# Moving the first expert tile's weight copy, bias scaling and Sigmoid warm-up into the ends of the two routing phases, plus a TensorE run-up before the expert phase

A Trainium2 kernel in raw Bass, reviewed for correctness before it was run.

## The reference

~~~python
import numpy as np
import jax
import jax.numpy as jnp
def _softmax(x, axis=-1):
    return jax.nn.softmax(x, axis=axis)
def _gelu(x):
    return jax.nn.gelu(x, approximate=True)
def _silu(x):
    return jax.nn.silu(x)
def _sigmoid(x):
    return jax.nn.sigmoid(x)
def _layernorm(x, axis=-1, eps=1e-05):
    m = jnp.mean(x, axis=axis, keepdims=True)
    v = jnp.var(x, axis=axis, keepdims=True)
    return (x - m) / jnp.sqrt(v + eps)
def _scatter_add(tgt, idx, src, axis=0):
    return tgt.at[idx].add(src)
def _segment_sum(src, seg, n):
    return jax.ops.segment_sum(src, seg, n)
kernel_name = 'mk_macaron_d1_jaxref_r8_068b1b'
def setup_inputs(seed: int=0):
    np.random.seed(seed)
    _w = jnp.asarray
    def _L0_attn_setup():
        import jax, jax.numpy as jnp
        import numpy as np
        HEADS = 16
        PHI = (1.0 + np.sqrt(5.0)) / 2.0
        def phi_bias(L):
            pos = jnp.arange(L, dtype=jnp.float32) * PHI % 1.0
            dist = jnp.abs(pos[:, None] - pos[None, :])
            return jnp.log(jnp.exp(-dist) + 1e-08)
        key = jax.random.key(seed)
        k1, k2, k3, k4 = jax.random.split(key, 4)
        B, L, D = (2, 256, 128)
        x = jax.random.normal(k1, (B, L, D), dtype=jnp.float32)
        w_qkv = jax.random.normal(k2, (D, 3 * D), dtype=jnp.float32) * D ** (-0.5)
        w_proj = jax.random.normal(k3, (D, D), dtype=jnp.float32) * D ** (-0.5)
        b_proj = jax.random.normal(k4, (D,), dtype=jnp.float32) * 0.01
        return {'x': x, 'w_qkv': w_qkv, 'w_proj': w_proj, 'b_proj': b_proj}
    _L0_attn_in = _L0_attn_setup()
    def _L0_ffn_setup():
        import jax, jax.numpy as jnp
        import numpy as np
        DIM = 128
        HIDDEN = 512
        E = 8
        B, S = (2, 512)
        key = jax.random.key(seed)
        ks = jax.random.split(key, 8)
        sd = 1.0 / np.sqrt(DIM)
        sh = 1.0 / np.sqrt(HIDDEN)
        return {'x': jax.random.normal(ks[0], (B, S, DIM), dtype=jnp.float32), 'router_w': jax.random.uniform(ks[1], (DIM, E), jnp.float32, -sd, sd), 'router_b': jax.random.uniform(ks[2], (E,), jnp.float32, -sd, sd), 'w1': jax.random.uniform(ks[3], (E, DIM, 2 * HIDDEN), jnp.float32, -sd, sd), 'b1': jax.random.uniform(ks[4], (E, 2 * HIDDEN), jnp.float32, -sd, sd), 'w2': jax.random.uniform(ks[5], (E, HIDDEN, DIM), jnp.float32, -sh, sh), 'b2': jax.random.uniform(ks[6], (E, DIM), jnp.float32, -sh, sh)}
    _L0_ffn_in = _L0_ffn_setup()
    _d = {'L0_attn_x': _L0_attn_in['x'], 'L0_attn_w_qkv': _L0_attn_in['w_qkv'], 'L0_attn_w_proj': _L0_attn_in['w_proj'], 'L0_attn_b_proj': _L0_attn_in['b_proj'], 'L0_ffn_router_w': _L0_ffn_in['router_w'], 'L0_ffn_router_b': _L0_ffn_in['router_b'], 'L0_ffn_w1': _L0_ffn_in['w1'], 'L0_ffn_b1': _L0_ffn_in['b1'], 'L0_ffn_w2': _L0_ffn_in['w2'], 'L0_ffn_b2': _L0_ffn_in['b2']}
    _x0 = _d['L0_attn_x']
    _d['L0_attn_x'] = jax.random.normal(jax.random.fold_in(jax.random.key(seed), 1), (4, 1024, 128), dtype=_x0.dtype)
    del _x0
    return _d
def reference(L0_attn_x, L0_attn_w_qkv, L0_attn_w_proj, L0_attn_b_proj, L0_ffn_router_w, L0_ffn_router_b, L0_ffn_w1, L0_ffn_b1, L0_ffn_w2, L0_ffn_b2):
    def _L0_attn_ref(x, w_qkv, w_proj, b_proj):
        import jax, jax.numpy as jnp
        import numpy as np
        HEADS = 16
        PHI = (1.0 + np.sqrt(5.0)) / 2.0
        def phi_bias(L):
            pos = jnp.arange(L, dtype=jnp.float32) * PHI % 1.0
            dist = jnp.abs(pos[:, None] - pos[None, :])
            return jnp.log(jnp.exp(-dist) + 1e-08)
        B, L, D = x.shape
        H = HEADS
        Dh = D // H
        scale = Dh ** (-0.5)
        qkv = (x @ w_qkv).reshape(B, L, 3, H, Dh)
        q = jnp.transpose(qkv[:, :, 0], (0, 2, 1, 3))
        k = jnp.transpose(qkv[:, :, 1], (0, 2, 1, 3))
        v = jnp.transpose(qkv[:, :, 2], (0, 2, 1, 3))
        attn = jnp.einsum('bhid,bhjd->bhij', q, k) * scale
        attn = attn + phi_bias(L)[None, None]
        attn = jax.nn.softmax(attn, axis=-1)
        out = jnp.einsum('bhij,bhjd->bhid', attn, v)
        out = jnp.transpose(out, (0, 2, 1, 3)).reshape(B, L, D)
        return out @ w_proj + b_proj
    def _L0_ffn_ref(x, router_w, router_b, w1, b1, w2, b2):
        import jax, jax.numpy as jnp
        import numpy as np
        DIM = 128
        HIDDEN = 512
        E = 8
        B, S = (2, 512)
        logits = jnp.einsum('bsd,de->bse', x, router_w) + router_b
        probs = jax.nn.softmax(logits, axis=-1)
        top1 = jnp.argmax(probs, axis=-1)
        out = jnp.zeros_like(x)
        for i in range(E):
            h = jnp.einsum('bsd,df->bsf', x, w1[i]) + b1[i]
            a, g = jnp.split(h, 2, axis=-1)
            y = jnp.einsum('bsh,hd->bsd', a * jax.nn.sigmoid(g), w2[i]) + b2[i]
            out = out + jnp.where((top1 == i)[..., None], y, 0.0)
        return out
    x = L0_attn_x
    x = x + 0.5 * _L0_ffn_ref(_layernorm(x, axis=-1), L0_ffn_router_w, L0_ffn_router_b, L0_ffn_w1, L0_ffn_b1, L0_ffn_w2, L0_ffn_b2)
    x = x + _L0_attn_ref(_layernorm(x, axis=-1), L0_attn_w_qkv, L0_attn_w_proj, L0_attn_b_proj)
    x = x + 0.5 * _L0_ffn_ref(_layernorm(x, axis=-1), L0_ffn_router_w, L0_ffn_router_b, L0_ffn_w1, L0_ffn_b1, L0_ffn_w2, L0_ffn_b2)
    return x
_drawn_inputs = setup_inputs
def setup_inputs(seed=0):
    import zlib
    import numpy as np
    out = dict(_drawn_inputs(seed))
    spreads = {}
    factors = {'L0_attn_b_proj': 3.85, 'L0_ffn_b1': 3.219}
    for name, (base, spread) in spreads.items():
        noise = np.random.default_rng([zlib.crc32(name.encode()), seed]).standard_normal(out[name].shape)
        drawn = base * np.exp(spread * noise) if base else spread * noise
        out[name] = jnp.asarray(drawn.astype(out[name].dtype))
    for name, factor in factors.items():
        out[name] = (out[name] * factor).astype(out[name].dtype)
    return out
~~~

## The kernel before

This version passed the check below.

Parts that the change does not touch are left out, as marked.

~~~python
from contextlib import ExitStack
import concourse.bass as bass
from concourse import mybir
P = 128
D = 128
B, L = 4, 1024
NTOK = B * L
NT = NTOK // P
HEADS, DH = 16, 8
NHEAD = B * HEADS
E, HID = 8, 512
ET = NT + E - 1
REGION = NTOK + P
SPARE = E - 1
ROW = 2 * D + 1
W1 = 2 * HID + 2 * HID // P
KT = L // P
HALF = 512
QUART = 256
VW = DH + 1
COMBO = 9 * DH
BIAS0, BIASN = COMBO, 6 * KT
MAX0 = BIAS0 + BIASN
TROWS = MAX0 + 2
SLOTS = 5
PARTS = "mhl", "hml"
STORES = 4
SROWS = 4 * DH
DIMSTEP = HEADS * 2 * L
SLOTSTEP = DH * DIMSTEP
BATCHSTEP = SLOTS * SLOTSTEP
PBLK = L
AHEAD = 5
LEAD = 2
XBUF = 4
NBUF = 4
LN_EPS = 1e-5
ALU = mybir.AluOpType
ACT = mybir.ActivationFunctionType
AX = mybir.AxisListType
F32 = mybir.dt.float32
BF16 = mybir.dt.bfloat16
I32 = mybir.dt.int32
C_ID, C_TRI, C_ONE, C_IOTA, C_BASE, C_CARRY, C_TOK, C_TILE = 0, 128, 256, 384, 392, 400, 440, 472
C_BASES = C_TILE + ET
C_PART = C_BASES + E
C_DIAG = C_PART + 1
C_END = C_DIAG + KT * P
class Mem:
    def __init__(self, nc, ctx):
        self.nc, self.ctx = nc, ctx
    def sb(self, name, shape, dt=F32):
        return self.ctx.enter_context(self.nc.sbuf_tensor(name, shape, dt))
    def ps(self, name, shape, dt=F32):
        return self.ctx.enter_context(self.nc.psum_tensor(name, shape, dt))
    def sem(self, name):
        return self.ctx.enter_context(self.nc.semaphore(name))
def scatter_group(nc, pool, d, g, n):
    row = ROW
    for t in range(4 * n, 4 * n + 4):
        pool.indirect_dma_start(
            out=d.sorted[g.turn], out_offset=bass.IndirectOffsetOnAxis(ap=g.pos[:, t:t + 1], axis=0),
            in_=g.rows[:, t * row:(t + 1) * row], in_offset=None).then_inc(g.s_put, 16)
def load_rows(sp, d, g, tag, n, row):
    sp.dma_start(g.xs[:, n, :], d.sorted[tag][bass.ds(row, P), :]).then_inc(g.s_xs[n], 16)
def tile_row_of(sp, g, i):
    return sp.value_load(g.trow[0:1, bass.ds(i, 1)], min_val=0, max_val=E * REGION + (SPARE - 1) * P)
def load_first_rows(sp, d, g, tag):
    sp.wait_ge(g.s_plan, 1)
    rows = [tile_row_of(sp, g, n) for n in range(XBUF - 1)]
    sp.wait_ge(g.s_spare[tag], 16)
    sp.wait_ge(g.s_put, 16 * NT)
    for n, row in enumerate(rows):
# ... lines 74 to 83 left out
def fill_regions(sp, d, turn, done):
    to = bass.AP(tensor=d.sorted[turn].tensor, offset=0, ap=[[ROW, P], [REGION * ROW, E], [1, ROW]])
    rows = bass.AP(tensor=d.padding.tensor, offset=0, ap=[[ROW, P], [P * ROW, E], [1, ROW]])
    sp.dma_start(to, rows).then_inc(done, 16)
def fill_spare(sp, d, turn, done):
    sp.dma_start(d.sorted[turn][E * REGION:, :], d.padding[E * P:, :]).then_inc(done, 16)
def plan_tiles(nc, dve, g, p):
# ... lines 91 to 101 left out
    nc.vector.tensor_scalar(p.whole[:], p.whole[:], 7, 7, ALU.logical_shift_right,
                            ALU.logical_shift_left)
    nc.vector.tensor_scalar(p.gap[:], p.gap[:], float(REGION), None, ALU.add)
    dve.drain()
    nc.vector.tensor_copy(p.pad[:], p.whole[:])
    dve.drain()
    nc.vector.tensor_tensor_scan(p.end[:], g.const[:, C_ONE:C_ONE + E], p.pad[:], 0.0, ALU.mult, ALU.add)
    nc.vector.tensor_scalar(p.step[:], p.pad[:], -1.0, float(REGION), ALU.mult, ALU.add)
    dve.drain()
    nc.vector.tensor_tensor(p.before[:], p.end[:].unsqueeze(1).to_broadcast([P, ET, E]),
                            tile_row.unsqueeze(2).to_broadcast([P, ET, E]), ALU.is_le)
    dve.drain()
    nc.vector.tensor_reduce(p.eidf[:], p.before[:], AX.X, ALU.add)
    nc.vector.tensor_tensor(p.below[:], p.before[:], p.gap[:].unsqueeze(1).to_broadcast([P, ET, E]), ALU.mult)
    dve.drain()
    nc.vector.tensor_scalar(g.eid[:], p.eidf[0:1, :], float(E - 1), None, ALU.min)
    nc.vector.tensor_tensor(p.before[:], p.before[:], p.step[:].unsqueeze(1).to_broadcast([P, ET, E]),
                            ALU.mult)
    nc.vector.tensor_reduce(p.limit[:], p.below[:], AX.X, ALU.add)
    dve.drain()
    nc.vector.tensor_reduce(p.rows[:], p.before[:], AX.X, ALU.add)
    nc.vector.tensor_scalar(p.limit[:], p.limit[:], p.top[:, 0:1], None, ALU.add)
    dve.drain()
    nc.vector.tensor_tensor(p.rows[:], p.rows[:], tile_row, ALU.add)
    dve.drain()
    nc.vector.tensor_tensor(g.trow[:], p.rows[0:1, :], p.limit[0:1, :], ALU.min).then_inc(g.s_plan, 1)
    nc.vector.tensor_tensor(g.twice[:], p.rows[:], p.limit[:], ALU.subtract)
    dve.drain()
    nc.vector.tensor_scalar(g.twice[:], g.twice[:], g.const[:, C_PART:C_PART + 1], float(NTOK), ALU.is_gt,
                            ALU.mult)
def phase_first(nc, d, g):
    groups = NT // 4
    with ExitStack() as ctx:
        m = Mem(nc, ctx)
        def sem(name):
            return m.sem(f"s_{name}_first")
        def sb(name, shape, dt=F32):
            return m.sb(f"{name}_first", shape, dt)
        def banks(name):
            return [m.ps(f"{name}{s}_first", [P, HALF]) for s in range(2)]
        stats, mv = sb("stats", [P, 2, 4, 6]), sb("mv", [P, 2, 4, 2])
        var, std, rstd = (sb(n, [P, 2, 4]) for n in ("var", "std", "rstd"))
        xT = sb("xT", [P, 2, HALF])
        psT = banks("psT")
        s_var, s_std, s_xn, s_tp, s_xT, s_used = (
            sem(n) for n in ("var", "std", "xn", "tp", "xT", "used"))
        xn, xt = g.xn, g.xt
        s_src = [sem(f"src{n}") for n in range(groups)]
        psL = banks("psL")
        logit, eq, row = (sb(n, [P, 2, 4, E]) for n in ("logit", "eq", "row"))
        hot, upto = sb("hot", [P, 2, E, 5]), sb("upto", [P, 2, E, 5])
        best, pick, posf = (sb(n, [P, 2, 4]) for n in ("best", "pick", "posf"))
        s_upto, s_rank, s_read, s_pos = sem("upto"), sem("rank"), sem("read"), sem("pos")
        plan = Plan(m, "first", psL[groups % 2])
        s_small = sem("small")
        block = ctx.enter_context(nc.Block(no_gpsimd_drain=True))
        def cols(n):
            return slice(n * HALF, (n + 1) * HALF)
        def live(n):
            return 0 <= n < groups
        @block.sync
        def _(sp):
            for n in range(groups):
                sp.dma_start(xt[:, 4 * n:4 * n + 4, :], d.x[:, cols(n)].rearrange("p (j d) -> p j d", d=D))\
                    .then_inc(s_src[n], 16)
# ... lines 167 to 172 left out
            fill_spare(sp, d, "a", g.s_spare["a"])
            sp.dma_start(g.w1, d.w1).then_inc(g.s_w, 16)
            sp.dma_start(g.w2, d.w2).then_inc(g.s_w, 16)
            sp.dma_start(g.b2, d.b2.partition_broadcast(P)).then_inc(g.s_w, 16)
            sp.dma_start(g.const[:, C_DIAG:], d.const[:, C_DIAG:]).then_inc(g.s_later, 16)
            sp.dma_start(g.wqkv[:], d.w_qkv).then_inc(g.s_later, 16)
# ... lines 179 to 191 left out
        def _(dve):
# ... lines 193 to 200 left out
            for t in range(-2, groups + 1):
# ... lines 202 to 215 left out
                if place:
                    dve.wait_ge(s_rank, t)
                    nc.vector.tensor_tensor(row[:, o], hot[:, o, :, 1:5].rearrange("p e j -> p j e"),
                                            psL[o][:, 4 * E:8 * E].rearrange("p (j e) -> p j e", e=E),
                                            ALU.mult).then_inc(s_read, 1)
                dve.drain()
                if choose:
# ... lines 223 to 236 left out
                if choose:
                    nc.vector.tensor_tensor(eq[:, s], eq[:, s], iota, ALU.mult)
                if live(fresh):
                    for j in range(4):
                        nc.vector.bn_aggr(mv[:, s, j, :], stats[:, s, j, :])
                dve.drain()
                if live(fresh):
                    nc.vector.tensor_scalar(var[:, s, :], mv[:, s, :, 1], LN_EPS, None, ALU.add)\
                        .then_inc(s_var, 1)
                if choose:
# ... lines 247 to 253 left out
                    nc.vector.tensor_tensor_scan(
                        upto[:, s].rearrange("p e j -> p (e j)"), g.const[:, C_CARRY:C_CARRY + 5 * E],
                        hot[:, s].rearrange("p e j -> p (e j)"), 0.0, ALU.mult, ALU.add)\
                        .then_inc(s_upto, 1)
                if live(fresh):
                    dve.wait_ge(s_std, fresh + 1)
                    nc.vector.reciprocal(rstd[:, s, :], std[:, s, :])
                    dve.drain()
            plan_tiles(nc, dve, g, plan)
        @block.tensor
        def _(pe):
            pe.wait_ge(s_small, 3 * 16)
            def turn(n):
                s = n % 2
                pe.wait_ge(s_xn, n + 1)
                if n >= 2:
                    pe.wait_ge(s_xT, n - 1)
                for j in range(4):
                    last = nc.tensor.transpose(psT[s][:, j * D:(j + 1) * D], xn[:, 4 * n + j, 0:D], g.ident)
                last.then_inc(s_tp, 1)
            def use(n):
# ... lines 275 to 278 left out
                for j in range(4):
                    last = nc.tensor.matmul(psL[s][:, j * E:(j + 1) * E], xT[:, s, j * D:(j + 1) * D],
                                            g.wr[:], start=True, stop=True)
                last.then_inc(s_used, 1)
            def rank(n):
# ... lines 284 to 286 left out
                nc.tensor.matmul(out, g.const[:, C_TRI:C_TRI + P],
                                 hot[:, s, :, 1:5].rearrange("p e j -> p j e"), start=True, stop=False)
                nc.tensor.matmul(out, g.const[:, C_ONE:C_ONE + P],
                                 upto[:, s, :, 0:4].rearrange("p e j -> p j e"), start=False,
                                 stop=True).then_inc(s_rank, 1)
                if n == groups - 1:
                    nc.tensor.matmul(psL[1 - s][:, 0:E], g.const[:, C_ONE:C_ONE + P], upto[:, s, :, 4],
                                     start=True, stop=True).then_inc(plan.s_cnt, 1)
            for t in range(-2, groups):
                if live(t + 1):
                    turn(t + 1)
                    use(t + 1)
                if live(t):
                    rank(t)
        @block.scalar
        def _(act):
            for t in range(-2, groups + 1):
                n, s = t + 1, (t + 1) % 2
                if live(n):
                    act.wait_ge(s_tp, n + 1)
                    if n >= 2:
                        act.wait_ge(s_used, n - 1)
                    nc.scalar.copy(xT[:, s, :], psT[s][:]).then_inc(s_xT, 1)
                n, s = t + 2, t % 2
                if live(n):
                    act.wait_ge(s_var, n + 1)
                    nc.scalar.activation(std[:, s, :], var[:, s, :], ACT.Sqrt).then_inc(s_std, 1)
def phase_attend(nc, d, g):
    groups = NT // 4
    with ExitStack() as ctx:
        m = Mem(nc, ctx)
        def banks(name):
            return [m.ps(f"{name}{s}_attend", [P, HALF]) for s in range(2)]
        stats, mv = m.sb("stats_attend", [P, 2, 4, 6]), m.sb("mv_attend", [P, 2, 4, 2])
        var, std, rstd = (m.sb(f"{n}_attend", [P, 2, 4]) for n in ("var", "std", "rstd"))
        xn, xT = m.sb("xn_attend", [P, 2, HALF]), m.sb("xT_attend", [P, 2, HALF])
        g.part = part = g.big[:, 2 * KT * PBLK - groups * 2 * 3 * HALF // 2:].bitcast(BF16)\
            .rearrange("p (n z a c) -> p n z a c", n=groups, z=2, a=3)
        minus = m.sb("minus", [P, P], BF16)
        psT, psV = m.ps("psT_attend", [P, HALF]), m.ps("psV_attend", [P, HALF])
        psM = m.ps("psM_attend", [P, 2, HALF])
        ORDER = [0, 4, 1, 5, 2]
# ... lines 329 to 334 left out
        s_s, s_max = g.s_s, g.s_max
        block = ctx.enter_context(nc.Block(no_gpsimd_drain=True))
        x = g.xt
        def cols(n):
# ... lines 339 to 369 left out
        def _(dve):
            nc.vector.tensor_scalar(minus[:], g.ident, -1.0, None, ALU.mult).then_inc(s_prep, 1)
            nc.vector.tensor_scalar(g.wqkv[:, 0:D], g.wqkv[:, 0:D], float(DH) ** -0.5, None, ALU.mult)\
                .then_inc(s_prep, 1)
            def maximum(n):
                dve.wait_ge(s_s, n + 1)
                nc.vector.tensor_reduce(g.nmax[0][:, ORDER[n]:ORDER[n] + 1], psM[:], AX.XY, ALU.max,
                                        negate=True).then_inc(s_max, 1)
            for t in range(-2, groups):
                n, s = t + 1, (t + 1) % 2
# ... lines 380 to 418 left out
        def _(pe):
            pe.wait_ge(s_prep, 2)
            def project(n, z):
# ... lines 422 to 426 left out
                nc.tensor.matmul(psQ[z][s][:], g.wqkv[:, z * D:(z + 1) * D], xT[:, s, :],
                                 start=True, stop=True).then_inc(s_qk, 1)
            def score(n):
                qt, u = ORDER[n], 2 * (n % 2)
# ... lines 431 to 480 left out
        def _(act):
            for t in range(-2, groups):
                n, s = t + 1, (t + 1) % 2
                if live(n):
                    act.wait_ge(s_tp, n + 1)
                    if n >= 2:
                        act.wait_ge(s_vp, n - 1)
                    nc.scalar.copy(xT[:, s, :], psT[:]).then_inc(s_xT, 1)
                if live(t):
                    for z in range(2):
# ... lines 491 to 504 left out
                        nc.scalar.copy(piece(n, z, "h"), psQ[z][s][:]).then_inc(s_hi, 1)
def phase_experts(nc, d, g, tag):
    to = d.results[tag]
    with ExitStack() as ctx:
        m = Mem(nc, ctx)
        xs, s_xs = g.xs, g.s_xs
        xb = m.sb(f"xb{tag}", [P, XBUF, D])
        ids = m.sb(f"ids{tag}", [P, XBUF], I32)
        xsT = m.sb(f"xsT{tag}", [P, 2, P])
        w1s = m.sb(f"w1s{tag}", [P, 2, W1])
        sig = m.sb(f"sig{tag}", [P, 2, HID])
        hid = m.sb(f"hid{tag}", [P, 2, HID])
        y = m.sb(f"y{tag}", [P, 2, D])
        warm = m.sb(f"warm{tag}", [1, 1])
        psA = [m.ps(f"psA{tag}{s}", [P, HID]) for s in range(2)]
        psG = [m.ps(f"psG{tag}{s}", [P, HID]) for s in range(2)]
        psY = [m.ps(f"psY{tag}{s}", [P, 512]) for s in range(2)]
        psX = m.ps(f"psX{tag}", [P, 512])
        S = {n: m.sem(f"s_{n}{tag}") for n in
             ("xt", "xsT", "w1s", "h", "sig", "hid", "id", "yp", "y", "go")}
        s_st = [m.sem(f"s_st{tag}{s}") for s in range(2)]
        block = ctx.enter_context(nc.Block(no_gpsimd_drain=True))
        T = ET
        LOOPS = (T - 7) // XBUF
        AFTER = XBUF + XBUF * LOOPS
        def steps(eng, step):
            for i in range(1 - XBUF, XBUF):
                step(i, i, i, 0)
            with eng.Fori(0, LOOPS) as q:
                for r in range(XBUF, 2 * XBUF):
                    step(q * XBUF + r, r, None, q)
            for i in range(AFTER, T + 1):
                step(i, i, i, 0)
        def live(at, lag):
            return at is None or 0 <= at - lag < T
        def later(at, lag, n):
            return at is None or at - lag >= n
        @block.sync
        def _(sp):
            def step(i, r, at, q):
                if live(at, -3) and later(at, 0, 0):
                    if later(at, -3, XBUF):
                        sp.wait_ge(S["xt"], i)
                        sp.wait_ge(S["id"], i)
# ... lines 549 to 551 left out
        def _(pool):
            def step(i, r, at, q):
                if live(at, 1):
# ... lines 555 to 557 left out
                    pool.indirect_dma_start(
                        out=to, in_=y[:, s, :], in_offset=None,
                        bounds_check=NTOK - 1, oob_is_err=False,
                        out_offset=bass.IndirectOffsetOnAxis(
                            ap=ids[:, (r + 3) % XBUF:(r + 3) % XBUF + 1], axis=0)).then_inc(s_st[s], 16)
            steps(pool, step)
            for s in range(2):
                pool.wait_ge(s_st[s], 16 * ((T + 1 - s) // 2))
        @block.tensor
        def _(pe):
            pe.wait_ge(g.s_w, 48)
            def step(i, r, at, q):
                s = r % 2
                if live(at, 0):
                    pe.wait_ge(S["xsT"], i + 1)
                    pe.wait_ge(S["w1s"], i + 1)
                    for a, (ps, used) in enumerate(((psG[s], "sig"), (psA[s], "hid"))):
                        if later(at, 0, 2):
                            pe.wait_ge(S[used], i - 1)
                        for c in range(4):
                            lo = (1 - a) * HID + c * P
                            last = nc.tensor.matmul(ps[:, c * P:(c + 1) * P], w1s[:, s, lo:lo + P],
                                                    xsT[:, s, :], start=True, stop=True)
                        last.then_inc(S["h"], 1)
                if live(at, -1):
                    pe.wait_ge(s_xs[(r + 1) % XBUF], 16 * (q + (r + 1) // XBUF + 1))
                    if later(at, -1, 1):
                        pe.wait_ge(S["xsT"], i + 1)
                    nc.tensor.transpose(psX[:, 0:P], xs[:, (r + 1) % XBUF, 0:D], g.ident)\
                        .then_inc(S["xt"], 1)
                if live(at, 1):
                    e = pe.value_load(g.eid[0:1, bass.ds(i - 1, 1)], min_val=0, max_val=E - 1)
                    pe.wait_ge(S["hid"], i)
                    if later(at, 1, 2):
                        pe.wait_ge(S["y"], i - 2)
                    for c in range(4):
                        last = nc.tensor.matmul(psY[1 - s][:, 0:D], hid[:, 1 - s, c * P:(c + 1) * P],
                                                g.w2[:, bass.ds(e * HID + c * P, P)],
                                                start=(c == 0), stop=(c == 3))
                    last.then_inc(S["yp"], 1)
            steps(pe, step)
        @block.vector
        def _(dve):
            dve.wait_ge(g.s_w, 48)
            nc.vector.tensor_scalar(g.b2, g.b2, 0.5, None, ALU.mult)
            dve.drain()
            def expert(i):
                return dve.value_load(g.eid[0:1, bass.ds(i, 1)], min_val=0, max_val=E - 1)
            def step(i, r, at, q):
                s = r % 2
                if live(at, -1):
                    e = expert(i + 1)
                    if later(at, -1, 2):
                        dve.wait_ge(S["h"], 2 * i)
                        dve.wait_ge(S["hid"], i)
                    nc.vector.tensor_copy(w1s[:, 1 - s, :], g.w1[:, bass.ds(e * W1, W1)])\
                        .then_inc(S["w1s"], 1)
                    dve.wait_ge(s_xs[(r + 1) % XBUF], 16 * (q + (r + 1) // XBUF + 1))
                    if later(at, -1, XBUF):
                        dve.wait_ge(s_st[1 - s], 16 * (2 * q + (r - 3) // 2 + 1))
                    nc.vector.tensor_tensor(xb[:, (r + 1) % XBUF, :], g.b2[:, bass.ds(e * D, D)],
                                            xs[:, (r + 1) % XBUF, D + 1:], ALU.add)
                    nc.vector.tensor_tensor(ids[:, (r + 1) % XBUF:(r + 1) % XBUF + 1],
                                            xs[:, (r + 1) % XBUF, D:D + 1],
                                            g.twice[:, bass.ds(i + 1, 1)], ALU.max).then_inc(S["id"], 1)
                if live(at, 1):
                    more = xb[:, (r + 3) % XBUF, :]
                    dve.drain()
                    dve.wait_ge(S["yp"], i)
                    if later(at, 1, 2):
                        dve.wait_ge(s_st[1 - s], 16 * (2 * q + (r - 3) // 2 + 1))
                    last = nc.vector.scalar_tensor_tensor(
                        out=y[:, 1 - s, :], in0=psY[1 - s][:, 0:D], scalar=0.5, in1=more,
                        op0=ALU.mult, op1=ALU.add)
                    last.then_inc(S["y"], 1)
                if live(at, 0):
                    if later(at, 0, 2):
                        dve.wait_ge(S["yp"], i - 1)
                    for c in range(4):
                        if c == 0:
                            dve.wait_ge(S["h"], 2 * i + 2)
                            dve.wait_ge(S["sig"], i + 1)
                        last = nc.vector.scalar_tensor_tensor(
                            out=hid[:, s, c * P:(c + 1) * P], in0=psA[s][:, c * P:(c + 1) * P],
                            scalar=w1s[:, s, 2 * HID + c:2 * HID + c + 1],
                            in1=sig[:, s, c * P:(c + 1) * P], op0=ALU.add, op1=ALU.mult)
                    last.then_inc(S["hid"], 1)
            steps(dve, step)
        @block.scalar
        def _(act):
            nc.scalar.activation(warm[:], g.const[0:1, 0:1], ACT.Sigmoid)
            def step(i, r, at, q):
                s = r % 2
                if live(at, 0):
                    act.wait_ge(S["h"], 2 * i + 1)
                    if later(at, 0, 2):
                        act.wait_ge(S["hid"], i - 1)
                    for c in range(4):
                        b = 2 * HID + 4 + c
                        last = nc.scalar.activation(sig[:, s, c * P:(c + 1) * P],
                                                    psG[s][:, c * P:(c + 1) * P], ACT.Sigmoid,
                                                    bias=w1s[:, s, b:b + 1])
                    last.then_inc(S["sig"], 1)
                if live(at, -1):
                    act.wait_ge(S["xt"], i + 2)
                    if later(at, -1, 2):
                        act.wait_ge(S["h"], 2 * i)
                    nc.scalar.copy(xsT[:, 1 - s, :], psX[:, 0:P]).then_inc(S["xsT"], 1)
# ... lines 666 to 673 left out
def store_rec(sp, d, g, b):
    sp.wait_ge(g.s_rec, b + 1)
    to = bass.AP(tensor=d.rec.tensor, offset=b * (HEADS * L), ap=[[P, P], [1, P]])
    sp.dma_start(to, g.rec[:, b % 2, :]).then_inc(g.s_rec_out[b], 16)
def load_rec(sp, d, g, b):
# ... lines 679 to 702 left out
def phase_attention_last(nc, d, g):
    with ExitStack() as ctx:
# ... lines 705 to 748 left out
        N = NHEAD
        ORDER = [0, 4, 1, 5, 2, 6, 3, 7]
        TURN = 16 * NBUF
        BANK = [n % 3 for n in range(TURN - 1)] + [1]
        BANK_AGE = [min(a for a in range(1, TURN) if BANK[n - a] == BANK[n]) for n in range(TURN)]
# ... lines 754 to 761 left out
        def live(at, head):
            return at is None or 0 <= at + head < N
        def later(at, head, n):
            return at is None or at + head >= n
        def filled(q, r, head):
# ... lines 767 to 772 left out
        def _(sp):
# ... lines 774 to 831 left out
            load_num(sp, d, g, 3)
            sp.dma_start(g.w1, d.w1).then_inc(g.s_w, 16)
            sp.dma_start(g.w2, d.w2).then_inc(g.s_w, 16)
            sp.dma_start(g.b2, d.b2.partition_broadcast(P)).then_inc(g.s_w, 16)
            load_first_rows(sp, d, g, "b")
        @block.tensor
        def _(pe):
# ... lines 839 to 929 left out
            def rank(n):
# ... lines 931 to 935 left out
                nc.tensor.matmul(out, g.const[:, C_ONE:C_ONE + P],
                                 upto[:, s, :, 0:4].rearrange("p e j -> p j e"), start=False,
                                 stop=True).then_inc(s_rank, 1)
                if n == groups - 1:
                    nc.tensor.matmul(psL[1 - s][:, 0:E], g.const[:, C_ONE:C_ONE + P], upto[:, s, :, 4],
                                     start=True, stop=True).then_inc(plan.s_cnt, 1)
            def between(at, p):
                if (at, p) == (N - 2, 0):
# ... lines 944 to 954 left out
            def spread(n):
# ... lines 956 to 960 left out
                for j in range(4):
                    k = 4 * s + j
                    last = nc.tensor.matmul(psD[s][:, j * P:(j + 1) * P], pickhead[:, k * P:(k + 1) * P],
                                            g.rec[:, (B - 1) % 2, :], start=True, stop=True)
                last.then_inc(s_spread, 1)
            steps(pe, step, -2, N + 1)
            for t in range(0, groups):
                if is_group(t + 1) and t + 1 >= LEAD:
                    turn(t + 1)
                if t == 3:
                    spread(groups - 2)
                    spread(groups - 1)
                if is_group(t + 3):
                    project(t + 3)
                if is_group(t + 1):
                    use(t + 1)
                rank(t)
        @block.vector
        def _(dve):
            nc.vector.memset(psV[:], 0.0).then_inc(s_one, 1)
            for s in range(2):
                nc.vector.memset(vst[s][:, :, DH:VW], 1.0).then_inc(s_one, 1)
            for s in range(2):
                nc.vector.memset(mpart[s][:, 2:4, :], 0.0).then_inc(s_one, 1)
            def step(i, r, at, q):
                for n in range(KT):
                    if at == N - 4 and n in (3, 5):
# ... lines 988 to 990 left out
                    if n == 2 and live(at, 1):
                        dve.wait_ge(s_mp, i + 2)
                        if later(at, 1, 2):
                            dve.wait_ge(s_mr[(r + 3) % NBUF], 64 * filled(q, r, -1))
                        nc.vector.transpose(mrow[(r + 1) % 2][:],
                                            mpart[(r + 1) % 2][:].rearrange("p a t -> p (a t)"))\
                            .then_inc(s_mt, 1)
                    if live(at, 2) and (at != -2 or n >= AHEAD):
                        qt = ORDER[n]
                        dve.wait_ge(s_s, 8 * (i + 2) + n + 1)
                        if n == 0 and later(at, 2, 2):
                            dve.wait_ge(s_mp, i + 1)
                        nc.vector.tensor_reduce(nmax[r % 2][:, qt:qt + 1], psS[n % 2][:], AX.XY, ALU.max,
                                                negate=True).then_inc(s_max, 1)
            def reciprocals(b):
                dve.wait_ge(g.s_den_in[b], 16)
# ... lines 1007 to 1009 left out
            def divide_last(n):
# ... lines 1011 to 1014 left out
                nc.vector.tensor_tensor(aT[:, n % 2, :], g.num[:, (B - 1) % 2, n % 2 * HALF:(n % 2 + 1) * HALF],
                                        psD[n % 2][:], ALU.mult).then_inc(s_aT_last, 1)
            def new_x(n):
                dve.wait_ge(s_o, n + 1)
# ... lines 1019 to 1045 left out
            for t in range(-2, groups + 1):
# ... lines 1047 to 1071 left out
                if place:
                    dve.wait_ge(s_rank, t)
                    nc.vector.tensor_tensor(row[:, o], hot[:, o, :, 1:5].rearrange("p e j -> p j e"),
                                            psL[o][:, 4 * E:8 * E].rearrange("p (j e) -> p j e", e=E),
                                            ALU.mult).then_inc(s_read, 1)
                dve.drain()
                if place:
# ... lines 1079 to 1090 left out
                if choose:
# ... lines 1092 to 1098 left out
                    nc.vector.tensor_tensor_scan(
                        upto[:, s].rearrange("p e j -> p (e j)"), g.const[:, C_CARRY:C_CARRY + 5 * E],
                        hot[:, s].rearrange("p e j -> p (e j)"), 0.0, ALU.mult, ALU.add)\
                        .then_inc(s_upto, 1)
                if ahead == groups - 3:
# ... lines 1104 to 1106 left out
                    inverse_root(s)
                elif is_group(fresh):
                    dve.wait_ge(s_std, fresh + 1 - LEAD)
                    nc.vector.reciprocal(rstd[:, s, :], std[:, s, :])
                    dve.drain()
                    nc.vector.scalar_tensor_tensor(out=less[:, s, :], in0=mv[:, s, :, 0], scalar=-1.0,
                                                   in1=rstd[:, s, :], op0=ALU.mult, op1=ALU.mult)\
                        .then_inc(s_rs, 1)
            plan_tiles(nc, dve, g, plan)
        @block.scalar
        def _(act):
            def step(i, r, at, q):
                for n in range(16):
                    if live(at, 0):
                        act.wait_ge(s_t, 16 * i + n + 1)
                        if n == 0 and later(at, 0, 2):
                            act.wait_ge(s_pv, i - 1)
                        if n == 0 and at in (0, 1):
                            for b in (2 * at, 2 * at + 1):
# ... lines 1126 to 1130 left out
                    if n == 0 and r % 2 == 1 and live(at, -2):
                        act.wait_ge(s_pv, i - 1)
                        s = (r - 3) // 2 % 2
                        if later(at, -3, 4):
                            act.wait_ge(s_os[s], 32 * (q + (r - 3) // 4))
                        nc.scalar.copy(osum[s][:], psV[:]).then_inc(s_ev, 1)
                    if at is not None and n % 4 == 3:
                        between(at, n // 4)
            def turned(n):
                s = n % 2
                act.wait_ge(s_tp, n + 1)
                if n >= 2:
                    act.wait_ge(s_used, n - 1)
                nc.scalar.copy(xT[:, s, :], psT).then_inc(s_xT, 1)
            def between(at, p):
                if (at, p) == (N - 1, 1):
                    turned(0)
                if (at, p) == (N, 3):
                    turned(1)
                    nc.scalar.activation(warm[:], g.const[0:1, 0:1], ACT.Sqrt)
            def normalise(n):
                s = n % 2
# ... lines 1153 to 1157 left out
            for n in (6, 7):
                for z in range(2):
                    store_parts(act, d, g, n, z)
            nc.scalar.activation(warm[:], g.const[0:1, 0:1], ACT.Exp)
            steps(act, step, -1, 66)
            for n in range(LEAD, groups):
                act.wait_ge(s_var, n + 1)
                nc.scalar.activation(std[:, n % 2, :], var[:, n % 2, :], ACT.Sqrt).then_inc(s_std, 1)
                normalise(n)
                turned(n)
        @block.gpsimd
        def _(pool):
            pool.wait_ge(s_one, 5)
            nc.gpsimd.memset(none[:], 0.0)
            pool.drain()
            diag = g.const[:, C_DIAG:C_DIAG + KT * P].rearrange("p (k q) -> p k q", q=P)
            def step(i, r, at, q):
                if live(at, 1):
                    mp, nm = mpart[(r + 1) % 2], nmax[(r + 1) % 2]
                    pool.wait_ge(s_max, 8 * (i + 2))
                    if later(at, 1, 2):
                        pool.wait_ge(s_mt, i)
                    if later(at, 0, 2):
                        pool.wait_ge(s_pv, i - 1)
                    nc.gpsimd.tensor_tensor(mp[:, 0, :], nm[:], none[:], ALU.add)
                    pool.drain()
                    nc.gpsimd.tensor_tensor(mp[:, 1, :], nm[:], mp[:, 0, :], ALU.subtract).then_inc(s_mp, 1)
                if live(at, 0):
                    if not live(at, 1):
                        pool.wait_ge(s_pv, i - 1)
                    nc.gpsimd.tensor_copy(
                        vst[r % 2][:, :, 0:DH].unsqueeze(1),
                        g.v[:, bass.ds(i, 1), :, :]).then_inc(s_vst, 1)
                    for h in range(2):
                        pool.wait_ge(s_exp, 16 * i + 8 * (h + 1))
                        dst = diag_blocks(prob[r % 2], h)
                        nc.gpsimd.tensor_tensor(dst, dst, diag[:, 4 * h:4 * h + 4, :],
                                                ALU.mult).then_inc(s_diag, 1)
                        if at is not None:
                            ahead(at, h)
# ... lines 1198 to 1229 left out
def build(nc, ins, out):
    d, g = Names(), Names()
    d.x, d.w_qkv, d.w_proj, d.b_proj, d.router_w, d.router_b = ins[0:6]
    d.w1, d.w2, d.b2, d.const, d.padding, d.pickhead, d.qbias, d.kbias = ins[6:14]
    d.sorted = {turn: nc.dram_tensor(f"sorted_{turn}", (E * REGION + SPARE * P, ROW), F32,
                                     kind="Internal").ap() for turn in "ab"}
    d.y = nc.dram_tensor("results", (NTOK, D), F32, kind="Internal").ap()
    d.results = {"a": d.y, "b": out}
    d.sums = nc.dram_tensor("weighted_sums", (NHEAD, 32, L), F32, kind="Internal").ap()
    d.rec = nc.dram_tensor("reciprocals", (B, HEADS, L), F32, kind="Internal").ap()
    d.qk = nc.dram_tensor("qk_parts", (B, SLOTS, DH, HEADS, 2, L), BF16, kind="Internal").ap()
    with ExitStack() as ctx:
# ... lines 1242 to 1249 left out
        g.wqkv = m.sb("wqkv", [P, 3 * D])
        g.wproj = m.sb("wproj", [P, D])
        g.bproj = m.sb("bproj", [P, D])
        g.s_later = m.sem("s_later")
        g.s_filled = {turn: m.sem(f"s_filled_{turn}") for turn in "ab"}
        g.s_spare = {turn: m.sem(f"s_spare_{turn}") for turn in "ab"}
        g.pos = m.sb("pos", [P, NT], I32)
        g.xs = m.sb("xs", [P, XBUF, ROW])
        g.eid = m.sb("eid", [1, ET], I32)
        g.trow = m.sb("trow", [1, ET], I32)
        g.twice = m.sb("twice", [P, ET])
        def experts(tag):
            g.s_w, g.s_put, g.s_plan = (m.sem(f"s_{n}{tag}") for n in ("w", "put", "plan"))
            g.s_xs = [m.sem(f"s_xs{tag}{n}") for n in range(XBUF)]
            g.turn = tag
        with ExitStack() as ectx:
            em = Mem(nc, ectx)
            g.w1, g.w2 = em.sb("w1a", [P, E * W1])[:], em.sb("w2a", [P, E * HID])[:]
            g.b2 = em.sb("b2a", [P, E * D])[:]
            experts("a")
            phase_first(nc, d, g)
            phase_experts(nc, d, g, "a")
        g.big = m.sb("big", [P, 2 * KT * PBLK])
# ... lines 1273 to 1296 left out
def kernel(L0_attn_x, L0_attn_w_qkv, L0_attn_w_proj, L0_attn_b_proj, L0_ffn_router_w, L0_ffn_router_b,
# ... lines 1298 to 1338 left out
    const[:, C_CARRY:C_CARRY + 5 * E] = np.tile([0.0, 1.0, 1.0, 1.0, 1.0], E)
# ... lines 1340 to 1364 left out
    ins = [nc.dram_tensor(n, a.shape, mybir.dt.from_np(a.dtype), kind="ExternalInput").ap()
           for n, a in arrays.items()]
    out = nc.dram_tensor("out_x", (NTOK, D), F32, kind="ExternalOutput").ap()
# ... lines 1368 to 1374 left out
~~~

## The change

The expert phase used to begin with serial work: wait for the weights, halve `b2`, copy tile 0's `w1` slice and load the Sigmoid table. The change does that work at the tail of the preceding phase, while the scatters and first row loads are still in flight. `w1s` becomes a buffer of the whole kernel so tile 0 can be staged early, and `S["w1s"]` now counts only tiles 1 onward. TensorE also issues eight throwaway matmuls once scatter group 6 has been issued, so that its clock is up when the first expert matmul arrives.

~~~diff
--- before.py
+++ after.py
@@ -31,8 +31,9 @@
 BATCHSTEP = SLOTS * SLOTSTEP
 PBLK = L
 AHEAD = 5
 LEAD = 2
+RUNUP, RUNGROUP = 8, 6
 XBUF = 4
 NBUF = 4
 LN_EPS = 1e-5
 ALU = mybir.AluOpType
@@ -60,8 +61,10 @@
     for t in range(4 * n, 4 * n + 4):
         pool.indirect_dma_start(
             out=d.sorted[g.turn], out_offset=bass.IndirectOffsetOnAxis(ap=g.pos[:, t:t + 1], axis=0),
             in_=g.rows[:, t * row:(t + 1) * row], in_offset=None).then_inc(g.s_put, 16)
+    if n == RUNGROUP:
+        pool.sem_inc(g.s_near, 1)
 def load_rows(sp, d, g, tag, n, row):
     sp.dma_start(g.xs[:, n, :], d.sorted[tag][bass.ds(row, P), :]).then_inc(g.s_xs[n], 16)
 def tile_row_of(sp, g, i):
     return sp.value_load(g.trow[0:1, bass.ds(i, 1)], min_val=0, max_val=E * REGION + (SPARE - 1) * P)
@@ -128,8 +131,18 @@
     nc.vector.tensor_tensor(g.twice[:], p.rows[:], p.limit[:], ALU.subtract)
     dve.drain()
     nc.vector.tensor_scalar(g.twice[:], g.twice[:], g.const[:, C_PART:C_PART + 1], float(NTOK), ALU.is_gt,
                             ALU.mult)
+def ready_first_tile(nc, dve, g):
+    dve.wait_ge(g.s_w, 48)
+    nc.vector.tensor_scalar(g.b2, g.b2, 0.5, None, ALU.mult)
+    dve.drain()
+    e = dve.value_load(g.eid[0:1, 0:1], min_val=0, max_val=E - 1)
+    nc.vector.tensor_copy(g.w1s[:, 0, :], g.w1[:, bass.ds(e * W1, W1)])
+def run_up(nc, pe, g, bank):
+    pe.wait_ge(g.s_near, 1)
+    for _ in range(RUNUP):
+        nc.tensor.matmul(bank[:, 0:2 * P], g.const[:, C_ONE:C_ONE + P], g.const[:, 0:2 * P], start=True, stop=True)
 def phase_first(nc, d, g):
     groups = NT // 4
     with ExitStack() as ctx:
         m = Mem(nc, ctx)
@@ -153,8 +166,9 @@
         best, pick, posf = (sb(n, [P, 2, 4]) for n in ("best", "pick", "posf"))
         s_upto, s_rank, s_read, s_pos = sem("upto"), sem("rank"), sem("read"), sem("pos")
         plan = Plan(m, "first", psL[groups % 2])
         s_small = sem("small")
+        warm = sb("warm", [1, 1])
         block = ctx.enter_context(nc.Block(no_gpsimd_drain=True))
         def cols(n):
             return slice(n * HALF, (n + 1) * HALF)
         def live(n):
@@ -259,8 +273,9 @@
                     dve.wait_ge(s_std, fresh + 1)
                     nc.vector.reciprocal(rstd[:, s, :], std[:, s, :])
                     dve.drain()
             plan_tiles(nc, dve, g, plan)
+            ready_first_tile(nc, dve, g)
         @block.tensor
         def _(pe):
             pe.wait_ge(s_small, 3 * 16)
             def turn(n):
@@ -297,8 +312,9 @@
                     turn(t + 1)
                     use(t + 1)
                 if live(t):
                     rank(t)
+            run_up(nc, pe, g, psT[0])
         @block.scalar
         def _(act):
             for t in range(-2, groups + 1):
                 n, s = t + 1, (t + 1) % 2
@@ -310,8 +326,9 @@
                 n, s = t + 2, t % 2
                 if live(n):
                     act.wait_ge(s_var, n + 1)
                     nc.scalar.activation(std[:, s, :], var[:, s, :], ACT.Sqrt).then_inc(s_std, 1)
+            nc.scalar.activation(warm[:], g.const[0:1, 0:1], ACT.Sigmoid)
 def phase_attend(nc, d, g):
     groups = NT // 4
     with ExitStack() as ctx:
         m = Mem(nc, ctx)
@@ -510,13 +527,12 @@
         xs, s_xs = g.xs, g.s_xs
         xb = m.sb(f"xb{tag}", [P, XBUF, D])
         ids = m.sb(f"ids{tag}", [P, XBUF], I32)
         xsT = m.sb(f"xsT{tag}", [P, 2, P])
-        w1s = m.sb(f"w1s{tag}", [P, 2, W1])
+        w1s = g.w1s
         sig = m.sb(f"sig{tag}", [P, 2, HID])
         hid = m.sb(f"hid{tag}", [P, 2, HID])
         y = m.sb(f"y{tag}", [P, 2, D])
-        warm = m.sb(f"warm{tag}", [1, 1])
         psA = [m.ps(f"psA{tag}{s}", [P, HID]) for s in range(2)]
         psG = [m.ps(f"psG{tag}{s}", [P, HID]) for s in range(2)]
         psY = [m.ps(f"psY{tag}{s}", [P, 512]) for s in range(2)]
         psX = m.ps(f"psX{tag}", [P, 512])
@@ -569,9 +585,10 @@
             def step(i, r, at, q):
                 s = r % 2
                 if live(at, 0):
                     pe.wait_ge(S["xsT"], i + 1)
-                    pe.wait_ge(S["w1s"], i + 1)
+                    if later(at, 0, 1):
+                        pe.wait_ge(S["w1s"], i)
                     for a, (ps, used) in enumerate(((psG[s], "sig"), (psA[s], "hid"))):
                         if later(at, 0, 2):
                             pe.wait_ge(S[used], i - 1)
                         for c in range(4):
@@ -597,11 +614,8 @@
                     last.then_inc(S["yp"], 1)
             steps(pe, step)
         @block.vector
         def _(dve):
-            dve.wait_ge(g.s_w, 48)
-            nc.vector.tensor_scalar(g.b2, g.b2, 0.5, None, ALU.mult)
-            dve.drain()
             def expert(i):
                 return dve.value_load(g.eid[0:1, bass.ds(i, 1)], min_val=0, max_val=E - 1)
             def step(i, r, at, q):
                 s = r % 2
@@ -609,10 +623,11 @@
                     e = expert(i + 1)
                     if later(at, -1, 2):
                         dve.wait_ge(S["h"], 2 * i)
                         dve.wait_ge(S["hid"], i)
-                    nc.vector.tensor_copy(w1s[:, 1 - s, :], g.w1[:, bass.ds(e * W1, W1)])\
-                        .then_inc(S["w1s"], 1)
+                    if later(at, -1, 1):
+                        nc.vector.tensor_copy(w1s[:, 1 - s, :], g.w1[:, bass.ds(e * W1, W1)])\
+                            .then_inc(S["w1s"], 1)
                     dve.wait_ge(s_xs[(r + 1) % XBUF], 16 * (q + (r + 1) // XBUF + 1))
                     if later(at, -1, XBUF):
                         dve.wait_ge(s_st[1 - s], 16 * (2 * q + (r - 3) // 2 + 1))
                     nc.vector.tensor_tensor(xb[:, (r + 1) % XBUF, :], g.b2[:, bass.ds(e * D, D)],
@@ -644,9 +659,8 @@
                     last.then_inc(S["hid"], 1)
             steps(dve, step)
         @block.scalar
         def _(act):
-            nc.scalar.activation(warm[:], g.const[0:1, 0:1], ACT.Sigmoid)
             def step(i, r, at, q):
                 s = r % 2
                 if live(at, 0):
                     act.wait_ge(S["h"], 2 * i + 1)
@@ -974,8 +988,9 @@
                     project(t + 3)
                 if is_group(t + 1):
                     use(t + 1)
                 rank(t)
+            run_up(nc, pe, g, psT)
         @block.vector
         def _(dve):
             nc.vector.memset(psV[:], 0.0).then_inc(s_one, 1)
             for s in range(2):
@@ -1112,8 +1127,9 @@
                     nc.vector.scalar_tensor_tensor(out=less[:, s, :], in0=mv[:, s, :, 0], scalar=-1.0,
                                                    in1=rstd[:, s, :], op0=ALU.mult, op1=ALU.mult)\
                         .then_inc(s_rs, 1)
             plan_tiles(nc, dve, g, plan)
+            ready_first_tile(nc, dve, g)
         @block.scalar
         def _(act):
             def step(i, r, at, q):
                 for n in range(16):
@@ -1164,8 +1180,9 @@
                 act.wait_ge(s_var, n + 1)
                 nc.scalar.activation(std[:, n % 2, :], var[:, n % 2, :], ACT.Sqrt).then_inc(s_std, 1)
                 normalise(n)
                 turned(n)
+            nc.scalar.activation(warm[:], g.const[0:1, 0:1], ACT.Sigmoid)
         @block.gpsimd
         def _(pool):
             pool.wait_ge(s_one, 5)
             nc.gpsimd.memset(none[:], 0.0)
@@ -1255,12 +1272,14 @@
         g.s_spare = {turn: m.sem(f"s_spare_{turn}") for turn in "ab"}
         g.pos = m.sb("pos", [P, NT], I32)
         g.xs = m.sb("xs", [P, XBUF, ROW])
         g.eid = m.sb("eid", [1, ET], I32)
+        g.w1s = m.sb("w1s", [P, 2, W1])
         g.trow = m.sb("trow", [1, ET], I32)
         g.twice = m.sb("twice", [P, ET])
         def experts(tag):
             g.s_w, g.s_put, g.s_plan = (m.sem(f"s_{n}{tag}") for n in ("w", "put", "plan"))
+            g.s_near = m.sem(f"s_near{tag}")
             g.s_xs = [m.sem(f"s_xs{tag}{n}") for n in range(XBUF)]
             g.turn = tag
         with ExitStack() as ectx:
             em = Mem(nc, ectx)
~~~

## The check

The check is the build for the chip, then a run in the instruction-level simulator with its race detector on. The run must end, and the outputs must be finite and agree with the reference within bounds. The ways it can end:

A. it passes
B. a data race: two accesses to the same memory (SBUF, PSUM or DRAM) that nothing orders, a PSUM bank conflict among them
C. a semaphore race: a wait that different increments can meet, or an increment or clear that is not ordered with a wait and can change what the wait sees
D. deadlock or hang: instructions wait on each other for ever, whether the build finds the cycle, the simulator stops, or the run times out
E. NaN or inf turns up in an output or on the way
F. wrong values: finite, but they differ from the reference by more than the check allows
G. a read of memory that was never written or still holds another tile's data, or an access out of bounds
H. the build refuses the kernel: no space, an operand or instruction that the hardware rules do not allow, or a check of the builder such as low-precision accumulation
I. the chip stops the program with an error

## The review, before the run

**`w1s` semaphore counts (highest risk).** VectorE now guards its copy with `if later(at, -1, 1)`. That is false only at `at = -1`, which is tile 0. Steps 0, 1, 2… stage tiles 1, 2, 3…, so after tile k is staged the semaphore holds k. TensorE waits `S["w1s"] >= i` under `later(at, 0, 1)`: 1 for tile 1, 2 for tile 2. In the `Fori` body `at` is None and both guards are true, so the offset of one holds on every trip. The last count is T-1 and the last wait is T-1.

**Tile 0's slot.** `ready_first_tile` writes `g.w1s[:, 0, :]` with no semaphore. TensorE, ScalarE and VectorE read it in the next Block. The Block boundary orders this, as it already orders TensorE's `value_load` of `g.eid`. The copy comes after the last explicit drain, so it relies on the Block exit draining VectorE. `no_gpsimd_drain=True` names GpSimd as the exempted engine, so the others should drain. This is the place that deserves the least trust.

**Slot reuse.** Slot 0 is next written for tile 2 at step 1, after `S["h"] >= 2` and `S["hid"] >= 1`. That covers the matmuls, the Sigmoid biases and VectorE's scalar reads of tile 0. Phase b restages slot 0 Blocks after phase a's last use.

**`b2`, `eid`, `twice`.** `wait_ge(g.s_w, 48)` needs all three weight DMAs, 3 × 16. SP issues them before `load_first_rows`, which waits on `s_plan`, already raised inside `plan_tiles`. There is no cycle in either phase. The drain after the `b2` scale also covers the final `g.twice` write, so removing the drain from the expert Block exposes neither. `g.eid` was drained several times before the new `value_load`.

**`s_near`.** There is one increment per phase, at `n == RUNGROUP` (6 of 0..7), and one wait of 1. `experts(tag)` creates a fresh semaphore for each tag. Scatter 6 depends on `rank(6)`, and TensorE reaches `run_up` only after `rank(7)`, so it withholds nothing Pool needs. The bare sequencer increment carries no data dependence; it is a timing hint only.

**PSUM under the run-up.** In phase_first the target is `psT[0]`. Its last reader is ScalarE's copy for group 6. `use(7)` reads group 7's `xT`, so it must follow the eighth `s_xT`, hence also the group 6 copy. In the attention phase `psT` is filled last by `turn(7)`; `use(7)` consumes the copied result before `rank(7)` and `run_up`. `psT` is 512 fp32 columns, one whole bank. The counts VectorE reads in `plan_tiles` sit in `psL`, which must be separate because `psL` is live alongside `psT`. The eight matmuls overwrite each other on one engine, in order (Trainium skill, "PSUM — Partial Sum Buffer"). Each has `start` and `stop`, no group is open, and nobody reads the result.

**Run-up operands.** Shapes are 128×128 by 128×256 into 256 fp32 columns. Columns 0:384 of `g.const` are already used by `rank` and the transposes. The `C_DIAG` DMA is disjoint from them.

**Warm-up activation.** ScalarE's read of `g.const[0:1, 0:1]` in phase_first follows `s_tp`. TensorE raised that after `s_small >= 48`, so the load is ordered transitively. `warm` already exists in the attention phase and is written there in the same way.

**Space.** `w1s` costs 2 × 1032 × 4 = 8256 bytes per partition, now also held through both attention phases. Visible long-lived buffers include `big` 65,536 and `xs` 4,112, with `rows` about 32,900. With guesses for the hidden allocations the attention phase lands around 185 KB, under the roughly 208 KiB usable (Trainium skill, "SBUF — State Buffer"). The hidden allocations keep a small build risk.

**Numerics.** The `b2` scale still happens once per load, and the copied weights are identical. No output arithmetic changes.

Chances: A 86%, B 4%, C 1%, D 2%, E 0.5%, F 1%, G 1%, H 4%, I 0.5%.

Forecast: A.

## The result

The version passed the check. It also gave the right result on a Trainium2 chip.

## An earlier try

An earlier version of this change failed with a semaphore race:

~~~text
SemaphoreRace: PE (I-707) waits for semaphore $106 s_puta >= 416, which can be met by Pool (I-124) (incremented it to 16), Pool (I-127) (incremented it to 32), Pool (I-130) (incremented it to 48), Pool (I-133) (incremented it to 64), Pool (I-137) (incremented it to 80), Pool (I-140) (incremented it to 96), Pool (I-143) (incremented it to 112), Pool (I-146) (incremented it to 128), Pool (I-150) (incremented it to 144), Pool (I-153) (incremented it to 160), Pool (I-156) (incremented it to 176), Pool (I-159) (incremented it to 192), Pool (I-163) (incremented it to 208), Pool (I-166) (incremented it to 224), Pool (I-169) (incremented it to 240), Pool (I-172) (incremented it to 256), Pool (I-176) (incremented it to 272), Pool (I-179) (incremented it to 288), Pool (I-182) (incremented it to 304), Pool (I-185) (incremented it to 320), Pool (I-189) (incremented it to 336), Pool (I-192) (incremented it to 352), Pool (I-195) (incremented it to 368), Pool (I-198) (incremented it to 384), Pool (I-202) (incremented it to 400), Pool (I-205) (incremented it to 416) and also by Pool (I-143) (incremented it to 112), Pool (I-146) (incremented it to 128), Pool (I-150) (incremented it to 144), Pool (I-153) (incremented it to 160), Pool (I-156) (incremented it to 176), Pool (I-159) (incremented it to [cut]
~~~

From that version to this one:

~~~diff
--- before.py
+++ after.py
@@ -26,19 +26,19 @@
 PARTS = "mhl", "hml"
 STORES = 4
 SROWS = 4 * DH
 DIMSTEP = HEADS * 2 * L
 SLOTSTEP = DH * DIMSTEP
 BATCHSTEP = SLOTS * SLOTSTEP
 PBLK = L
 AHEAD = 5
 LEAD = 2
-SCATTERED, RUNUP = 26, 8
+RUNUP, RUNGROUP = 8, 6
 XBUF = 4
 NBUF = 4
 LN_EPS = 1e-5
 ALU = mybir.AluOpType
 ACT = mybir.ActivationFunctionType
 AX = mybir.AxisListType
 F32 = mybir.dt.float32
 BF16 = mybir.dt.bfloat16
 I32 = mybir.dt.int32
@@ -56,18 +56,20 @@
         return self.ctx.enter_context(self.nc.psum_tensor(name, shape, dt))
     def sem(self, name):
         return self.ctx.enter_context(self.nc.semaphore(name))
 def scatter_group(nc, pool, d, g, n):
     row = ROW
     for t in range(4 * n, 4 * n + 4):
         pool.indirect_dma_start(
             out=d.sorted[g.turn], out_offset=bass.IndirectOffsetOnAxis(ap=g.pos[:, t:t + 1], axis=0),
             in_=g.rows[:, t * row:(t + 1) * row], in_offset=None).then_inc(g.s_put, 16)
+    if n == RUNGROUP:
+        pool.sem_inc(g.s_near, 1)
 def load_rows(sp, d, g, tag, n, row):
     sp.dma_start(g.xs[:, n, :], d.sorted[tag][bass.ds(row, P), :]).then_inc(g.s_xs[n], 16)
 def tile_row_of(sp, g, i):
     return sp.value_load(g.trow[0:1, bass.ds(i, 1)], min_val=0, max_val=E * REGION + (SPARE - 1) * P)
 def load_first_rows(sp, d, g, tag):
     sp.wait_ge(g.s_plan, 1)
     rows = [tile_row_of(sp, g, n) for n in range(XBUF - 1)]
     sp.wait_ge(g.s_spare[tag], 16)
     sp.wait_ge(g.s_put, 16 * NT)
@@ -131,19 +133,19 @@
     nc.vector.tensor_scalar(g.twice[:], g.twice[:], g.const[:, C_PART:C_PART + 1], float(NTOK), ALU.is_gt,
                             ALU.mult)
 def ready_first_tile(nc, dve, g):
     dve.wait_ge(g.s_w, 48)
     nc.vector.tensor_scalar(g.b2, g.b2, 0.5, None, ALU.mult)
     dve.drain()
     e = dve.value_load(g.eid[0:1, 0:1], min_val=0, max_val=E - 1)
     nc.vector.tensor_copy(g.w1s[:, 0, :], g.w1[:, bass.ds(e * W1, W1)])
 def run_up(nc, pe, g, bank):
-    pe.wait_ge(g.s_put, 16 * SCATTERED)
+    pe.wait_ge(g.s_near, 1)
     for _ in range(RUNUP):
         nc.tensor.matmul(bank[:, 0:2 * P], g.const[:, C_ONE:C_ONE + P], g.const[:, 0:2 * P], start=True, stop=True)
 def phase_first(nc, d, g):
     groups = NT // 4
     with ExitStack() as ctx:
         m = Mem(nc, ctx)
         def sem(name):
             return m.sem(f"s_{name}_first")
         def sb(name, shape, dt=F32):
@@ -1270,18 +1272,19 @@
         g.s_spare = {turn: m.sem(f"s_spare_{turn}") for turn in "ab"}
         g.pos = m.sb("pos", [P, NT], I32)
         g.xs = m.sb("xs", [P, XBUF, ROW])
         g.eid = m.sb("eid", [1, ET], I32)
         g.w1s = m.sb("w1s", [P, 2, W1])
         g.trow = m.sb("trow", [1, ET], I32)
         g.twice = m.sb("twice", [P, ET])
         def experts(tag):
             g.s_w, g.s_put, g.s_plan = (m.sem(f"s_{n}{tag}") for n in ("w", "put", "plan"))
+            g.s_near = m.sem(f"s_near{tag}")
             g.s_xs = [m.sem(f"s_xs{tag}{n}") for n in range(XBUF)]
             g.turn = tag
         with ExitStack() as ectx:
             em = Mem(nc, ectx)
             g.w1, g.w2 = em.sb("w1a", [P, E * W1])[:], em.sb("w2a", [P, E * HID])[:]
             g.b2 = em.sb("b2a", [P, E * D])[:]
             experts("a")
             phase_first(nc, d, g)
             phase_experts(nc, d, g, "a")
~~~

## Which parts matter

Each of these was run through the same check:

- the change without its part at lines 573 to 614 (from `pe.wait_ge(S["w1s"], i + 1)`) of the kernel before: passed the check

## Why

The pass rests on five separate orderings.

**The count on `S["w1s"]`.** `T = ET = NT + E - 1 = 39`. `if later(at, -1, 1)` skips the copy only at step -1, so the expert phase makes 38 copies, for tiles 1 to 38. TensorE waits with `pe.wait_ge(S["w1s"], i)` for tiles 1 to 38, and the last wait asks for exactly 38. Keeping `i + 1` with the guarded copy would ask for 39 out of 38 and hang. Keeping the unguarded copy with the wait for `i` would let TensorE read a slot while it is being written. Neither half was run.

**Tile 0's slot.** At step -1 the old copy went to `w1s[:, 1 - s, :]` with `s = 1`, which is slot 0. `ready_first_tile` writes `g.w1s[:, 0, :]`, the same slot. No semaphore joins it to its readers; the end of the Block does. The race detector accepted this. The slot is next rewritten for tile 2, after `dve.wait_ge(S["h"], 2 * i)` and `dve.wait_ge(S["hid"], i)` at `i = 1`.

**The run-up's wait.** The earlier try decides here. It waited for `16 * SCATTERED = 416` on `s_put`, which 32 scatter DMAs raise to 512. The tool reported that the wait "can be met by" one set of 26 Pool increments "and also by" another set whose printed part begins at I-143. Several scatters are in flight on one semaphore, so 416 does not say which scatters have finished. SP's `sp.wait_ge(g.s_put, 16 * NT)` avoids this because only all 32 can meet it. The final version has one `pool.sem_inc(g.s_near, 1)` at `n == RUNGROUP` and one wait for 1, on a semaphore made anew in `experts(tag)`. It says only that 28 scatters have been issued, not that any has landed. That is enough, since the run-up reads only `g.const`.

**The run-up's PSUM target.** In the first phase `psT[0]` last holds group 6. ScalarE's copy raises `s_xT`, and `use(6)` multiplies the copied `xT`, so the copy comes before `run_up`. The `s_xT` wait in `turn(7)` alone would not show it: it is `s_xT >= 6`, which covers group 5's copy. In the attention phase the single `psT` last holds group 7, and `use(7)` orders its copy in the same way. A run-up not ordered after the matching `use` could write a bank that ScalarE is still reading (not run).

**No cycle through the weights.** VectorE raises `s_plan` in `plan_tiles` and then waits for `s_w`. SP issues the three weight DMAs and then waits for `s_plan`. Neither wait precedes what the other side needs.

**What the part left out shows.** Lines 573 to 614 cover the TensorE wait, the expert phase's `b2` block and the copy. Without that part, tile 0 is copied twice with the same values and the old counts agree with each other, so the staging by itself is harmless. That variant also runs `nc.vector.tensor_scalar(g.b2, g.b2, 0.5, None, ALU.mult)` twice per load, leaving a quarter of `b2` where half is wanted, and it still passed. `b2` is drawn within 1/√512 ≈ 0.044, so the direct error is at most about 0.011 per expert phase.

The pass is therefore weak evidence for the `b2` factor. What shows it right is the code: one scaling in `ready_first_tile`, and the old one removed. No run settles which mechanism at the Block's end makes the last copy visible, or whether the run-up saves time.

## On a chip

This version also gave the right result on a Trainium2 chip, and no fault in correctness is known. The simulator pass does not show that eight throwaway matmuls bring TensorE to its full clock: the Trainium skill's "TensorE: Matmul & The Clock Gate" ties that to a free-running activity window, and no timing is shown.

## The review in hindsight

The forecast was right. The deciding step was counting the shifted semaphore: "after tile k is staged the semaphore holds k", carried through to "The last count is T-1 and the last wait is T-1." The review also read `s_near` correctly, as one increment, one wait, and "a timing hint only". The single increment is the property the failed earlier wait on `s_put` lacked. For `psT[0]` it rightly rested on the `use` step rather than on the `s_xT` wait in `turn`.

It named tile 0's unsemaphored copy, ordered only by the Block's end, as the place of least trust. That was a fair choice, and the race detector raised nothing there.

Its sentence "The b2 scale still happens once per load" was correct and came from reading the code. The run with a part left out shows how much that reading mattered: a version that scales `b2` twice passes the same check, so that slip would not have been reported. The review's space estimate used guesses for hidden allocations and said so; the build accepted the kernel.

## What to carry to other kernels

When the first trip's work moves out of a loop, recount every semaphore the loop raises: change the increments and the waits together, and compare the last wait with the last count. A wait for part of a total on a semaphore that several in-flight DMAs raise does not say which of them finished when nothing orders the rest after that part; one cure is to wait for the full total, and another, where only the issue of the transfers matters, is to give that event its own semaphore with one increment, which says nothing about landed data. When an in-place scaling moves, confirm in the code that it runs exactly once per load, because a small operand scaled twice can stay within the check's bounds. Before scratch matmuls reuse a PSUM bank, find the wait that proves its last reader is done.
